# Early share of the interleaved NF4 dequantisation in the KV phase, with a tidy of the PSUM bank lists

A Trainium2 kernel in raw Bass, reviewed for correctness before it was run.

## The reference

~~~python
import numpy as np
import jax
import jax.numpy as jnp
def _softmax(x, axis=-1):
    return jax.nn.softmax(x, axis=axis)
def _gelu(x):
    return jax.nn.gelu(x, approximate=True)
def _silu(x):
    return jax.nn.silu(x)
def _sigmoid(x):
    return jax.nn.sigmoid(x)
def _layernorm(x, axis=-1, eps=1e-05):
    m = jnp.mean(x, axis=axis, keepdims=True)
    v = jnp.var(x, axis=axis, keepdims=True)
    return (x - m) / jnp.sqrt(v + eps)
def _scatter_add(tgt, idx, src, axis=0):
    return tgt.at[idx].add(src)
def _segment_sum(src, seg, n):
    return jax.ops.segment_sum(src, seg, n)
kernel_name = 'mk_xattn_ffn_d1_seqx_r8_1b8aec'
def setup_inputs(seed: int=0):
    np.random.seed(seed)
    _w = jnp.asarray
    def _rec_inputs():
        import jax
        import jax.numpy as jnp
        _rk = jax.random.key(seed)
        x = -0.0002928 + 1 * jax.random.normal(jax.random.fold_in(_rk, 1), (8, 128, 512), jnp.float32)
        _lenS = 128 - jax.random.randint(jax.random.fold_in(_rk, 7), (8,), 0, max(1, 128 // 4) + 1, jnp.int32)
        _lenS2 = 128 - jax.random.randint(jax.random.fold_in(_rk, 8), (8,), 0, max(1, 128 // 4) + 1, jnp.int32)
        _ctx_4096P = jax.random.normal(jax.random.fold_in(_rk, 11), (8, 16, 512), jnp.float32)
        _ctx_4096c = jax.random.dirichlet(jax.random.fold_in(_rk, 511), 0.3 * jnp.ones((16,), jnp.float32), (8, 128))
        _ctx_4096t = jnp.einsum('bsk,bkd->bsd', _ctx_4096c, _ctx_4096P)
        _ctx_4096t = _ctx_4096t * jax.lax.rsqrt(jnp.mean(jnp.square(_ctx_4096t)) + 1e-12) * 0.953939
        ctx_4096 = -2.8382e-05 + 0.999851 * (_ctx_4096t + 0.3 * jax.random.normal(jax.random.fold_in(_rk, 611), (8, 128, 512), jnp.float32))
        _validS = jnp.arange(128)[None, :] < _lenS[:, None]
        _validS2 = jnp.arange(128)[None, :] < _lenS2[:, None]
        _causal = jnp.tril(jnp.ones((128, 128), dtype=bool))
        mask_1x1xSxS2_ff0 = jnp.where(jnp.ones((1, 1, 128, 128), dtype=bool), 0.0, -1000000000.0).astype(jnp.float32)
        return (x, ctx_4096, mask_1x1xSxS2_ff0)
    x, ctx_4096, mask_1x1xSxS2_ff0 = _rec_inputs()
    def _L0_xattn_setup():
        import jax, jax.numpy as jnp
        import numpy as np
        NUM_HEADS = 32
        NUM_KV_HEADS = 8
        HEAD_DIM = 128
        HIDDEN = 512
        EPS = 1e-05
        def rmsnorm(x, w, eps=EPS):
            xf = x.astype(jnp.float32)
            var = jnp.mean(xf * xf, axis=-1, keepdims=True)
            return w * (xf * jax.lax.rsqrt(var + eps)).astype(x.dtype)
        key = jax.random.key(seed)
        ks = jax.random.split(key, 10)
        B, Q, KV = (1, 128, 6404)
        s = 1.0 / np.sqrt(HIDDEN)
        return {'hidden_states': jax.random.normal(ks[0], (B, Q, HIDDEN), jnp.float32), 'cross_attention_states': jax.random.normal(ks[1], (B, KV, HIDDEN), jnp.float32), 'attention_mask': jnp.zeros((B, 1, Q, KV), jnp.float32), 'q_proj_w': jax.random.normal(ks[2], (NUM_HEADS * HEAD_DIM, HIDDEN), jnp.float32) * s, 'k_proj_w': jax.random.normal(ks[3], (NUM_KV_HEADS * HEAD_DIM, HIDDEN), jnp.float32) * s, 'v_proj_w': jax.random.normal(ks[4], (NUM_KV_HEADS * HEAD_DIM, HIDDEN), jnp.float32) * s, 'o_proj_w': jax.random.normal(ks[5], (HIDDEN, NUM_HEADS * HEAD_DIM), jnp.float32) * s, 'q_norm_w': jnp.ones((HEAD_DIM,), jnp.float32), 'k_norm_w': jnp.ones((HEAD_DIM,), jnp.float32)}
    _L0_xattn_all = _L0_xattn_setup()
    _L0_xattn_in = {k: v for k, v in _L0_xattn_all.items() if k in ('q_proj_w', 'k_proj_w', 'v_proj_w', 'o_proj_w', 'q_norm_w', 'k_norm_w')}
    del _L0_xattn_all
    def _L0_ffn_setup():
        import jax, jax.numpy as jnp
        import numpy as np
        NF4_CODE = jnp.array([-1.0, -0.6961928009986877, -0.5250730514526367, -0.39491748809814453, -0.28444138169288635, -0.18477343022823334, -0.09105003625154495, 0.0, 0.07958029955625534, 0.16093020141124725, 0.24611230194568634, 0.33791524171829224, 0.44070982933044434, 0.5626170039176941, 0.7229568362236023, 1.0], dtype=jnp.float32)
        BLOCKSIZE = 64
        def nf4_quant_dequant(w):
            shape = w.shape
            flat = w.reshape(-1, BLOCKSIZE)
            absmax = jnp.max(jnp.abs(flat), axis=1, keepdims=True)
            normalized = flat / jnp.where(absmax == 0, 1.0, absmax)
            bounds = (NF4_CODE[:-1] + NF4_CODE[1:]) * 0.5
            idx = jnp.searchsorted(bounds, normalized)
            return (NF4_CODE[idx] * absmax).reshape(shape)
        key = jax.random.key(seed)
        k1, k2, k3, kx = jax.random.split(key, 4)
        D, H = (512, 1376)
        scale = 0.02
        w1 = jax.random.normal(k1, (H, D), jnp.float32) * scale
        w2 = jax.random.normal(k2, (H, D), jnp.float32) * scale
        w3 = jax.random.normal(k3, (D, H), jnp.float32) * scale
        x = jax.random.normal(kx, (2, 256, D), jnp.float32)
        return {'x': x, 'w1': w1, 'w2': w2, 'w3': w3}
    _L0_ffn_all = _L0_ffn_setup()
    _L0_ffn_in = {k: v for k, v in _L0_ffn_all.items() if k in ('w1', 'w2', 'w3')}
    del _L0_ffn_all
    return {'x': x, 'ctx_4096': ctx_4096, 'mask_1x1xSxS2_ff0': mask_1x1xSxS2_ff0, 'L0_xattn_q_proj_w': _L0_xattn_in['q_proj_w'], 'L0_xattn_k_proj_w': _L0_xattn_in['k_proj_w'], 'L0_xattn_v_proj_w': _L0_xattn_in['v_proj_w'], 'L0_xattn_o_proj_w': _L0_xattn_in['o_proj_w'], 'L0_xattn_q_norm_w': _L0_xattn_in['q_norm_w'], 'L0_xattn_k_norm_w': _L0_xattn_in['k_norm_w'], 'L0_ffn_w1': _L0_ffn_in['w1'], 'L0_ffn_w2': _L0_ffn_in['w2'], 'L0_ffn_w3': _L0_ffn_in['w3']}
def reference(x, ctx_4096, mask_1x1xSxS2_ff0, L0_xattn_q_proj_w, L0_xattn_k_proj_w, L0_xattn_v_proj_w, L0_xattn_o_proj_w, L0_xattn_q_norm_w, L0_xattn_k_norm_w, L0_ffn_w1, L0_ffn_w2, L0_ffn_w3):
    import jax
    import jax.numpy as jnp
    def _L0_xattn_ref(hidden_states, cross_attention_states, attention_mask, q_proj_w, k_proj_w, v_proj_w, o_proj_w, q_norm_w, k_norm_w):
        import jax, jax.numpy as jnp
        import numpy as np
        NUM_HEADS = 32
        NUM_KV_HEADS = 8
        HEAD_DIM = 128
        HIDDEN = 512
        EPS = 1e-05
        def rmsnorm(x, w, eps=EPS):
            xf = x.astype(jnp.float32)
            var = jnp.mean(xf * xf, axis=-1, keepdims=True)
            return w * (xf * jax.lax.rsqrt(var + eps)).astype(x.dtype)
        B, Q, _ = hidden_states.shape
        KV = cross_attention_states.shape[1]
        n_rep = NUM_HEADS // NUM_KV_HEADS
        q = (hidden_states @ q_proj_w.T).reshape(B, Q, NUM_HEADS, HEAD_DIM).transpose(0, 2, 1, 3)
        k = (cross_attention_states @ k_proj_w.T).reshape(B, KV, NUM_KV_HEADS, HEAD_DIM).transpose(0, 2, 1, 3)
        v = (cross_attention_states @ v_proj_w.T).reshape(B, KV, NUM_KV_HEADS, HEAD_DIM).transpose(0, 2, 1, 3)
        q = rmsnorm(q, q_norm_w)
        k = jnp.repeat(k, n_rep, axis=1)
        v = jnp.repeat(v, n_rep, axis=1)
        k = rmsnorm(k, k_norm_w)
        scale = 1.0 / np.sqrt(HEAD_DIM)
        scores = jnp.einsum('bhqd,bhkd->bhqk', q, k) * scale + attention_mask
        attn = jax.nn.softmax(scores.astype(jnp.float32), axis=-1).astype(q.dtype)
        out = jnp.einsum('bhqk,bhkd->bhqd', attn, v)
        out = out.transpose(0, 2, 1, 3).reshape(B, Q, NUM_HEADS * HEAD_DIM)
        return out @ o_proj_w.T
    def _L0_ffn_ref(x, w1, w2, w3):
        import jax, jax.numpy as jnp
        import numpy as np
        NF4_CODE = jnp.array([-1.0, -0.6961928009986877, -0.5250730514526367, -0.39491748809814453, -0.28444138169288635, -0.18477343022823334, -0.09105003625154495, 0.0, 0.07958029955625534, 0.16093020141124725, 0.24611230194568634, 0.33791524171829224, 0.44070982933044434, 0.5626170039176941, 0.7229568362236023, 1.0], dtype=jnp.float32)
        BLOCKSIZE = 64
        def nf4_quant_dequant(w):
            shape = w.shape
            flat = w.reshape(-1, BLOCKSIZE)
            absmax = jnp.max(jnp.abs(flat), axis=1, keepdims=True)
            normalized = flat / jnp.where(absmax == 0, 1.0, absmax)
            bounds = (NF4_CODE[:-1] + NF4_CODE[1:]) * 0.5
            idx = jnp.searchsorted(bounds, normalized)
            return (NF4_CODE[idx] * absmax).reshape(shape)
        dq1 = nf4_quant_dequant(w1)
        dq2 = nf4_quant_dequant(w2)
        dq3 = nf4_quant_dequant(w3)
        gate = jnp.einsum('bsd,hd->bsh', x, dq1)
        up = jnp.einsum('bsd,hd->bsh', x, dq2)
        h = jax.nn.silu(gate) * up
        return jnp.einsum('bsh,dh->bsd', h, dq3)
    x = x + _L0_xattn_ref(_layernorm(x, axis=-1), ctx_4096, mask_1x1xSxS2_ff0, L0_xattn_q_proj_w, L0_xattn_k_proj_w, L0_xattn_v_proj_w, L0_xattn_o_proj_w, L0_xattn_q_norm_w, L0_xattn_k_norm_w)
    x = x + _L0_ffn_ref(_layernorm(x, axis=-1), L0_ffn_w1, L0_ffn_w2, L0_ffn_w3)
    return x
_drawn_inputs = setup_inputs
def setup_inputs(seed=0):
    import zlib
    import numpy as np
    out = dict(_drawn_inputs(seed))
    spreads = {'L0_xattn_q_norm_w': (1.0, 0.2), 'L0_xattn_k_norm_w': (1.0, 0.2)}
    factors = {}
    for name, (base, spread) in spreads.items():
        noise = np.random.default_rng([zlib.crc32(name.encode()), seed]).standard_normal(out[name].shape)
        drawn = base * np.exp(spread * noise) if base else spread * noise
        out[name] = jnp.asarray(drawn.astype(out[name].dtype))
    for name, factor in factors.items():
        out[name] = (out[name] * factor).astype(out[name].dtype)
    return out
~~~

## The kernel before

This version passed the check below.

Parts that the change does not touch are left out, as marked.

~~~python
import concourse.bass as bass
from concourse import mybir
from contextlib import ExitStack
import numpy as np
F32 = mybir.dt.float32
F32R = mybir.dt.float32r
BF16 = mybir.dt.bfloat16
ALU = mybir.AluOpType
ACT = mybir.ActivationFunctionType
AX = mybir.AxisListType
P = 128
B = 8
S = 128
D = 512
KT = D // P
HD = 128
G = 8
J = 4
N = G * B
F = 1376
FT = F // P
FR = F - FT * P
TILES = FT + 1
EPS = 1e-5
LN_EPS = 1e-5
GC = D // HD
KV_SLABS = G // GC
KV_UNITS = 2 * KV_SLABS * B
CODE = np.array([-1.0, -0.6961928009986877, -0.5250730514526367, -0.39491748809814453,
                 -0.28444138169288635, -0.18477343022823334, -0.09105003625154495, 0.0,
                 0.07958029955625534, 0.16093020141124725, 0.24611230194568634, 0.33791524171829224,
                 0.44070982933044434, 0.5626170039176941, 0.7229568362236023, 1.0], np.float32)
BOUND = ((CODE[:-1] + CODE[1:]) * np.float32(0.5)).astype(np.float32)
ZERO = 7
BOUNDS = len(BOUND)
BLK = 64
FLAT = F * D // P
W3R = FLAT // F
COLS = FLAT + TILES * 2 * D
QC = 512
CHUNKS = -(-COLS // QC)
FIRST = COLS - (CHUNKS - 1) * QC
FQ = 6
FQ_STEP = 4
Q0 = CHUNKS - 3 * G - FQ
QF = CHUNKS - FQ
W3_CHUNKS = 1 + (FLAT - FIRST) // QC
assert FLAT % F == 0 and FIRST % BLK == 0 and (FLAT - FIRST) % QC == 0 and D == QC and Q0 % 3 == 0
ORDER = [7, 0, 8, 1, 9, 2, 10, 3, 11, 4, 12, 5, 13, 6, 14]
RING = 5
def build(nc, x, ctxT, mask, wqT, wkT, wvT, woT, qnw, knw, wff, out):
    dq_dram = nc.dram_tensor("dq_scratch", [P, COLS], F32).ap()
    v_dram = nc.dram_tensor("v_scratch", [G, P, B, HD], F32).ap()
    dq3 = dq_dram[:, 0:FLAT].rearrange("p (r h) -> p r h", r=W3R)
    wq_v = wqT.rearrange("(k p) n -> p k n", p=P)
    wk_v = wkT.rearrange("(k p) n -> p k n", p=P)
    wv_v = wvT.rearrange("(k p) n -> p k n", p=P)
    wo_v = woT.rearrange("(h p) n -> p h n", p=P)
    ctx_v = ctxT.rearrange("(k p) n -> p k n", p=P)
    es = ExitStack()
    with es:
        def sb(name, shape, dt=F32):
            return es.enter_context(nc.sbuf_tensor(name, shape, dt))
        def ps(name):
            return es.enter_context(nc.psum_tensor(name, [P, 512], F32))
        def sem(name):
            return es.enter_context(nc.semaphore(name))
        resid = sb("resid", [P, B, D])
        xT_hi = sb("xT_hi", [P, KT, B * S], F32R)
        xT_lo = sb("xT_lo", [P, KT, B * S], F32R)
        early = sb("early", [P, 2 * KT * B * S], F32R)
        ctx_hi = early[:, 0:KT * B * S].rearrange("p (k n) -> p k n", k=KT)
        ctx_lo = early[:, KT * B * S:].rearrange("p (k n) -> p k n", k=KT)
        wo_sb = early[:, 0:6144].rearrange("p (j l n) -> p j l n", j=6, l=2)
        o_hi_sb = early[:, 6144:7168].rearrange("p (r n) -> p r n", r=2)
        o_lo_sb = early[:, 7168:8192].rearrange("p (r n) -> p r n", r=2)
        hT_hi = early[:, 0:2048].rearrange("p (r n) -> p r n", r=2)
        hT_lo = early[:, 2048:4096].rearrange("p (r n) -> p r n", r=2)
        kT = sb("kT", [P, G, B * S])
        ring = sb("ring", [P, 2, 2, KT, 512], F32R)
        wT = ring[:, :, :, :, :].rearrange("p s l k n -> p s (l k n)")
        raw = sb("raw", [P, KT, 512])
        wo_raw = sb("wo_raw", [P, J, 512])
        v_sb = sb("v_sb", [P, B, HD])
        wqk = sb("wqk", [P, 1])
        qn_sb = sb("qn_sb", [P, 1])
        kn_sb = sb("kn_sb", [P, 1])
        mask_sb = sb("mask_sb", [P, S])
        ident = sb("ident", [P, P])
        neg_half = sb("neg_half", [P, B])
        hd_eps = sb("hd_eps", [P, J])
        ln_eps = sb("ln_eps", [P, 4])
        q_sb = sb("q_sb", [P, 2, 512])
        sq_sb = sb("sq_sb", [P, 512])
        qT_sb = sb("qT_sb", [P, 2, 512])
        sp_sb = sb("sp_sb", [P, 4, 512])
        s_sb = sp_sb[:, 0:2, :]
        p_sb = sp_sb[:, 2:4, :]
        pT_sb = sb("pT_sb", [P, 2, 512])
        ctx_raw = [wo_raw[:, :, :], sp_sb[:, :, :]]
        ssq = sb("ssq", [P, 4, J])
        var = sb("var", [P, J])
        ln_var_sb = sb("ln_var_sb", [P, B])
        rq = sb("rq", [P, 4, J])
        nmax = sb("nmax", [P, 2, J])
        psum_ = sb("psum_", [P, 2, J])
        rsum = sb("rsum", [P, 2, J])
        stats = sb("stats", [P, B, 6])
        mv = sb("mv", [P, B, 2])
        rstd = sb("rstd", [P, B])
        nf_raw = sb("nf_raw", [P, QC])
        nf_n = sb("nf_n", [P, 3, QC])
        nf_sign = sb("nf_sign", [P, RING, QC], BF16)
        nf_pos = sb("nf_pos", [P, QC])
        nf_neg = sb("nf_neg", [P, QC])
        nf_dq = sb("nf_dq", [P, QC])
        amax = sb("amax", [P, QC // BLK])
        safe = sb("safe", [P, 3, QC // BLK])
        rmax = sb("rmax", [P, QC // BLK])
        wn = kT[:, :, :].rearrange("p g n -> p (g n)")[:, 0:2 * 1536].rearrange("p (s c n) -> p s c n", s=2, c=3)
        side_sb = q_sb
        silu_sb = s_sb
        h_sb = p_sb
        proj_ps = [ps("proj_ps0"), ps("proj_ps1")]
        turn_ps = ps("turn_ps")
        s_ps = [ps("s_ps0"), ps("s_ps1")]
        pT_ps = ps("pT_ps")
        oT_ps = ps("oT_ps")
        attn_ps = ps("attn_ps")
        x_in, small_in, mask_in = sem("x_in"), sem("small_in"), sem("mask_in")
        ctx_in = [sem(f"ctx_in{b}") for b in range(B)]
        raw_in = [sem(f"raw_in{k}") for k in range(KT)]
        wo_in = [sem(f"wo_in{j}") for j in range(J)]
        v_in = [sem("v_in0"), sem("v_in1")]
        v_out = [sem("v_out0"), sem("v_out1")]
        nf_in, nf_out = sem("nf_in"), sem("nf_out")
        wn_in = [[sem(f"w{c + 1}_in{par}") for par in range(2)] for c in range(3)]
        y_out = sem("y_out")
        const_zero, const_set, const_done, wqk_done = (sem(n) for n in ("const_zero", "const_set", "const_done", "wqk_done"))
        ctx_hi_done, ctx_lo_done = sem("ctx_hi_done"), sem("ctx_lo_done")
        slab_hi, slab_lo = sem("slab_hi"), sem("slab_lo")
        wo_hi_done, wo_lo_done = sem("wo_hi_done"), sem("wo_lo_done")
        kv_ready, kv_squared, kv_ssq, kv_var, kv_rk = (sem(n) for n in ("kv_ready", "kv_squared", "kv_ssq", "kv_var", "kv_rk"))
        k_normed, k_turned, k_stored, v_copied = (sem(n) for n in ("k_normed", "k_turned", "k_stored", "v_copied"))
        ln_stats, ln_mv, ln_var, ln_rstd, ln_x, ln_turned, ln_hi, ln_lo = (
            sem(n) for n in ("ln_stats", "ln_mv", "ln_var", "ln_rstd", "ln_x", "ln_turned", "ln_hi", "ln_lo"))
        q_ready, q_copied, q_squared, q_ssq, q_var, q_rq = (
            sem(n) for n in ("q_ready", "q_copied", "q_squared", "q_ssq", "q_var", "q_rq"))
        qT_ready, qT_copied, s_ready, s_scaled, s_max, p_exp, p_rsum, p_normed = (
            sem(n) for n in ("qT_ready", "qT_copied", "s_ready", "s_scaled", "s_max", "p_exp", "p_rsum", "p_normed"))
        pT_ready, pT_copied, oT_ready, oT_hi, oT_lo, attn_ready, attn_added = (
            sem(n) for n in ("pT_ready", "pT_copied", "oT_ready", "oT_hi", "oT_lo", "attn_ready", "attn_added"))
        nf_amax, nf_safe, nf_rmax, nf_normed, nf_signed, nf_chained, nf_summed, nf_scaled = (
            sem(n) for n in ("nf_amax", "nf_safe", "nf_rmax", "nf_normed", "nf_signed", "nf_chained", "nf_summed", "nf_scaled"))
        w_turned, w_hi, w_lo, gate_ready, up_ready, silu_done, h_done, h_hi, h_lo, down_ready, down_added, side_copied, side_added = (
            sem(n) for n in ("w_turned", "w_hi", "w_lo", "gate_ready", "up_ready", "silu_done", "h_done",
                             "h_hi", "h_lo", "down_ready", "down_added", "side_copied", "side_added"))
        block = es.enter_context(nc.Block())
        def wait(eng, s, count):
            if not isinstance(count, int) or count > 0:
                eng.wait_ge(s, count)
        def live(n):
            return not isinstance(n, int) or 0 <= n < N
        def wo_part(l, g, j):
            return wo_sb[:, 2 + j, l, :] if j >= 2 else wo_sb[:, (g % 2) * 2 + j, l, :]
        def ctx_batch(b):
            return ctx_raw[b // 4][:, :, b % 4 * S:(b % 4 + 1) * S]
        def slab_slot(m):
            return ring[:, m % 2, :, :, :]
        def heads(ap):
            return ap.rearrange("p (j n) -> p j n", j=J)
        def kv_kind(c):
            return c // B, c % B, c < KV_SLABS * B
        kv_ps = [proj_ps[0], proj_ps[1], s_ps[0], s_ps[1]]
        wT_ps = [turn_ps, pT_ps]
        down_ps = [oT_ps, attn_ps]
        def x_ps(n):
            if n < B:
                return (oT_ps, attn_ps)[n % 2]
            return kv_ps[n - B] if n < B + 4 else (oT_ps, attn_ps, proj_ps[1], s_ps[1])[n % 4]
        def x_rows(n):
            return qT_sb[:, n % 2, :] if n < B or n % 4 < 2 else q_sb[:, n % 2, :]
        SIDE = (3, 7)
        ADDED = [m for m in range(B) if m not in SIDE]
        LAST_ADD = len(ADDED) * (TILES - 1)
        def down_bank(t, m):
            banks = [oT_ps, attn_ps, turn_ps, pT_ps]
            return banks[m % 4] if isinstance(t, int) and t == TILES - 1 else banks[m % 2]
        def n_par(s, lag):
            return (s - lag) % 2
        def has_tile(t):
            return not isinstance(t, int) or 0 <= t < TILES
        def has_side(t):
            return not isinstance(t, int) or 0 <= t < TILES - 1
        def rows_of(t):
            return FR if isinstance(t, int) and t == TILES - 1 else P
        def wT_part(par, c, l, M):
            at = 2048 * l + 512 * c
            return wT[:, par, at:at + KT * M].rearrange("p (k m) -> p k m", k=KT)
        def by_row(ap):
            return ap.rearrange("p (n r) -> p r n", r=W3R)
        def w3_part(par, l, M):
            at = 2048 * l + 1024
            return wT[0:M, par, at:at + D]
        def chunk_ap(tensor, q):
            if isinstance(q, int) and q == 0:
                return tensor[:, 0:FIRST]
            return tensor[:, bass.ds((q - 1) * QC + FIRST, QC)]
        def cols_of(q):
            return FIRST if isinstance(q, int) and q == 0 else QC
        def early_bounds(c, lead):
            if c < NF_UNIT:
                return []
            lo, hi = (lead + (Q0 * BOUNDS + AHEAD) * (c + i - NF_UNIT) // (KV_UNITS - NF_UNIT) for i in range(2))
            return [divmod(n, BOUNDS) for n in range(0 if c == NF_UNIT else lo, hi)]
        NF_UNIT = 4
        WO_STEP = {0: [0], 1: [1], 3: [2, 3]}
        CUTS = [0, 2, 4, 6, 8, 10, 12, 14, 15, 17, 19, 21, 22, 24, 26, 28, 29, 30, 33, 35, 37, 39, 41, 43, 45]
        LEAD = 3
        AHEAD = 10
        def bounds_in(g, s, part, lead):
            if isinstance(g, int) and g >= G:
                return []
            lo, hi = (CUTS[3 * s + part + i] + lead for i in range(2))
            if isinstance(g, int) and g == 0:
                lo = max(lo, AHEAD + lead)
            end = 3 * BOUNDS if isinstance(g, int) and g == G - 1 else hi
            return [divmod(n, BOUNDS) for n in range(lo, min(hi, end))]
        @block.sync
        def _(sp):
            def load_slab(m, src):
                for k in range(KT):
                    wait(sp, slab_lo, (m - 1) * KT + k + 1)
                    sp.dma_start(raw[:, k, :], src[:, k, :]).then_inc(raw_in[k], 16)
            def load_wo(g):
                for j in range(J):
                    wait(sp, wo_lo_done, (g - 1) * J + j + 1)
                    sp.dma_start(wo_raw[:, j, :], wo_v[:, g * J + j, :]).then_inc(wo_in[j], 16)
            def load_v(g, half):
                wait(sp, oT_ready, g * B - (4 if half == 0 else 0))
                sp.dma_start(v_sb[:, 4 * half:4 * half + 4, :], v_dram[g, :, 4 * half:4 * half + 4, :])\
                    .then_inc(v_in[half], 16)
            def nf_load(q):
                wait(sp, nf_normed, q)
                sp.dma_start(nf_raw[:, 0:cols_of(q)], chunk_ap(wff, q)).then_inc(nf_in, 16)
            def nf_store(q):
                wait(sp, nf_scaled, q + 1)
                sp.dma_start(chunk_ap(dq_dram, q), nf_dq[:, 0:cols_of(q)]).then_inc(nf_out, 16)
            kv_src = [wk_v[:, :, 0:512], wk_v[:, :, 512:1024], wv_v[:, :, 0:512], wv_v[:, :, 512:1024]]
            def load_ctx(b):
                sp.dma_start(ctx_batch(b), ctx_v[:, :, b * S:(b + 1) * S]).then_inc(ctx_in[b], 16)
            load_ctx(0)
            load_slab(0, kv_src[0])
            for b in range(1, 4):
                load_ctx(b)
            sp.dma_start(qn_sb[:, :], qnw.rearrange("(p a) -> p a", a=1)).then_inc(small_in, 16)
            sp.dma_start(kn_sb[:, :], knw.rearrange("(p a) -> p a", a=1)).then_inc(small_in, 16)
            for b in range(4, B):
                load_ctx(b)
            nf_load(0)
            load_slab(1, kv_src[1])
            sp.dma_start(resid[:, :, :], x.rearrange("b s d -> s b d")).then_inc(x_in, 16)
            sp.dma_start(mask_sb[:, :], mask[0, 0, :, :]).then_inc(mask_in, 16)
            nf_load(1)
            load_slab(2, kv_src[2])
            load_slab(3, kv_src[3])
            nf_load(2)
            nf_store(0)
            load_slab(4, wq_v[:, :, 0:512])
            nf_load(3)
            nf_store(1)
            sp.wait_ge(ctx_lo_done, B)
            def body(g, last):
                q = Q0 + 3 * g
                nf_load(q + 1)
                load_wo(g)
                if not last:
                    load_slab(5 + g, wq_v[:, :, bass.ds((g + 1) * 512, 512)])
                if isinstance(g, int) and g == 0:
                    for p in range(2):
                        sp.wait_ge(v_out[p], 16 * KV_SLABS * B // 2)
                load_v(g, 0)
                nf_store(q - 1)
                load_v(g, 1)
                nf_load(q + 2)
                nf_store(q)
                if not last:
                    nf_load(q + 3)
                nf_store(q + 1)
            body(0, False)
            with sp.Fori(1, G - 1) as g:
                body(g, False)
            body(G - 1, True)
            sp.wait_ge(s_ready, N)
            def load_part(t, par, M, c):
                wait(sp, w_turned, 3 * (t - 2) + c + 1)
                if c < 2:
                    sp.wait_ge(nf_out, 16 * (W3_CHUNKS + 2 * t + c + 1))
                    sp.dma_start(wn[0:M, par, c, :], dq_dram[0:M, bass.ds(t * (2 * D) + (FLAT + c * D), D)])\
                        .then_inc(wn_in[c][par], 16)
                else:
                    sp.wait_ge(nf_out, 16 * W3_CHUNKS)
                    sp.dma_start(wn[:, par, 2, 0:KT * M].rearrange("p (r m) -> p r m", r=W3R),
                                 dq3[:, :, bass.ds(t * P, M)]).then_inc(wn_in[c][par], 16)
            def ffn(t, par, quantise):
                if quantise:
                    nf_load(t + (QF - FQ_STEP))
                    nf_store(t + (QF - FQ_STEP - 1))
                if has_tile(t):
                    load_part(t, par, rows_of(t), 1)
                if has_tile(t + 1):
                    load_part(t + 1, 1 - par, rows_of(t + 1), 0)
                    load_part(t + 1, 1 - par, rows_of(t + 1), 2)
            load_part(0, 0, P, 0)
            load_part(0, 0, P, 2)
            for t in range(FQ_STEP):
                ffn(t, t % 2, False)
            with sp.Fori(FQ_STEP // 2, (FQ_STEP + FQ) // 2 - 1) as tt:
                for par in range(2):
                    ffn(tt * 2 + par, par, True)
            for t in range(FQ_STEP + FQ - 2, FQ_STEP + FQ):
                ffn(t, t % 2, True)
            nf_store(CHUNKS - 1)
            load_part(TILES - 1, (TILES - 1) % 2, FR, 1)
            for m in range(B):
                sp.wait_ge(down_added, LAST_ADD + m + 1)
                sp.dma_start(out[m, :, :], resid[:, m, :]).then_inc(y_out, 16)
            sp.wait_ge(y_out, 16 * B)
        def in_phase0(g, s, lag):
            return isinstance(g, int) and g == 0 and s - lag in (0, 1)
        def at(g, s, lag):
            return g + (s - lag) // B, (s - lag) % B, B * g + s - lag
        @block.tensor
        def _(pe):
            def turn(bank, src, cols, rows=P):
                for k in range(len(src)):
                    mm = pe.transpose(bank[0:cols, k * rows:(k + 1) * rows], src[k], ident[0:rows, 0:rows])
                return mm
            def three_pass(bank, pairs):
                for n, (a_hi, a_lo, b_hi, b_lo) in enumerate(pairs):
                    pe.matmul(bank, a_hi, b_hi, start=(n == 0), stop=False)
                    pe.matmul(bank, a_hi, b_lo, start=False, stop=False)
                    mm = pe.matmul(bank, a_lo, b_hi, start=False, stop=(n == len(pairs) - 1))
                return mm
            def tokens(ap, k, b):
                return ap[:, k, b * S:(b + 1) * S]
            def kv(c):
                m, b, _ = kv_kind(c)
                if m == 0:
                    pe.wait_ge(ctx_lo_done, b + 1)
                if c > 0:
                    pe.wait_ge(slab_lo, KT * (m + 1))
                if 4 <= c < KV_SLABS * B + 4:
                    pe.wait_ge(k_normed, c - 3)
                elif c >= 4:
                    pe.wait_ge(v_copied, c - 3 - KV_SLABS * B)
                pairs = [(tokens(ctx_hi, k, b), tokens(ctx_lo, k, b), slab_slot(m)[:, 0, k, :], slab_slot(m)[:, 1, k, :])
                         for k in range(KT)]
                if c > 0:
                    three_pass(kv_ps[c % 4][:, :], pairs).then_inc(kv_ready, 1)
                    return
                for k, (a_hi, a_lo, b_hi, b_lo) in enumerate(pairs):
                    pe.wait_ge(slab_lo, k + 1)
                    pe.matmul(kv_ps[0][:, :], a_hi, b_hi, start=(k == 0), stop=False)
                    pe.matmul(kv_ps[0][:, :], a_hi, b_lo, start=False, stop=False)
                    mm = pe.matmul(kv_ps[0][:, :], a_lo, b_hi, start=False, stop=(k == KT - 1))
                mm.then_inc(kv_ready, 1)
            def turn_k(c):
                pe.wait_ge(k_normed, c + 1)
                wait(pe, k_stored, c)
                turn(turn_ps, [q_sb[:, c % 2, j * HD:(j + 1) * HD] for j in range(J)], P).then_inc(k_turned, 1)
            def turn_x(n):
                pe.wait_ge(ln_x, n + 1)
                if B <= n < B + 2:
                    pe.wait_ge(q_squared, N)
                elif B + 2 <= n < B + 4:
                    pe.wait_ge(s_scaled, N)
                elif n == B + 4:
                    pe.wait_ge(oT_lo, N)
                elif n == B + 5:
                    pe.wait_ge(attn_added, N)
                elif n >= B + 6:
                    pe.wait_ge(ln_lo, B + 4)
                if n < B:
                    wait(pe, ln_lo, n - 1)
                turn(x_ps(n), [x_rows(n)[:, k * P:(k + 1) * P] for k in range(KT)], P).then_inc(ln_turned, 1)
            def queries(g, s):
                gg, b, n = at(g, s, 0)
                if live(n):
                    pe.wait_ge(slab_lo, KT * (2 * KV_SLABS + gg + 1))
                    wait(pe, q_squared, n - 1)
                    if isinstance(n, int) and n < 2:
                        pe.wait_ge(v_copied, KV_SLABS * B - 3 + n)
                    if isinstance(n, int) and n < B:
                        pe.wait_ge(ln_lo, n + 1)
                    slab = ring[:, gg % 2, :, :, :]
                    three_pass(proj_ps[n_par(s, 0)][:, :], [
                        (tokens(xT_hi, k, b), tokens(xT_lo, k, b), slab[:, 0, k, :], slab[:, 1, k, :])
                        for k in range(KT)]).then_inc(q_ready, 1)
            pe.wait_ge(const_done, 1)
            for c in range(KV_UNITS):
                if c >= KV_UNITS - 2:
                    queries(0, c - KV_UNITS + 2)
                kv(c)
                if 0 <= c - 3 < KV_SLABS * B:
                    turn_k(c - 3)
                if 0 <= c - 17 < B:
                    turn_x(c - 17)
            def step(g, s):
                _, _, n = at(g, s, 3)
                if live(n):
                    pe.wait_ge(p_normed, n + 1)
                    wait(pe, pT_copied, n)
                    turn(pT_ps, [p_sb[:, n_par(s, 3), j * S:(j + 1) * S] for j in range(J)], P).then_inc(pT_ready, 1)
                def project(heads_of):
                    gg, _, n = at(g, s, 4)
                    if not live(n):
                        return
                    if heads_of[0] == 0:
                        pe.wait_ge(oT_lo, n + 1)
# ... lines 421 to 423 left out
                    for j in heads_of:
# ... lines 425 to 427 left out
                        w_hi_, w_lo_ = (wo_part(l, gg, j) for l in range(2))
                        pe.matmul(attn_ps[:, :], oh, w_hi_, start=(j == 0), stop=False)
                        pe.matmul(attn_ps[:, :], oh, w_lo_, start=False, stop=False)
                        mm = pe.matmul(attn_ps[:, :], ol, w_hi_, start=False, stop=(j == J - 1))
                    if heads_of[-1] == J - 1:
                        mm.then_inc(attn_ready, 1)
# ... lines 434 to 443 left out
                if live(n):
# ... lines 445 to 447 left out
                    if isinstance(n, int) and n == 0:
                        pe.wait_ge(ln_lo, B)
                    pe.matmul(oT_ps[:, :], v_sb[:, b, :], pT_sb[:, n_par(s, 3), :], start=True, stop=True)\
                        .then_inc(oT_ready, 1)
                gg, b, n = at(g, s, 1)
# ... lines 453 to 551 left out
        def _(act):
# ... lines 553 to 627 left out
            def step(g, s):
# ... lines 629 to 656 left out
                if live(n):
                    act.wait_ge(oT_ready, n + 1)
                    wait(act, attn_ready, n - 1)
                    if isinstance(n, int) and n == 0:
                        act.wait_ge(kv_ready, KV_UNITS)
                    act.activation(o_hi_sb[:, n_par(s, 3), :], oT_ps[:, :], ACT.Copy).then_inc(oT_hi, 1)
                signs(1)
                signs(2)
# ... lines 665 to 744 left out
        def _(dve):
# ... lines 746 to 847 left out
            def step(g, s):
# ... lines 849 to 862 left out
                if live(n):
                    dve.wait_ge(attn_ready, n + 1)
                    wait(dve, attn_added, n)
                    dve.tensor_tensor(resid[:, b, :], resid[:, b, :], attn_ps[:, :], ALU.add).then_inc(attn_added, 1)
                if mine and s in WO_STEP:
                    for j in WO_STEP[s]:
# ... lines 869 to 879 left out
                if live(n):
                    r = n_par(s, 3)
                    dve.wait_ge(oT_hi, n + 1)
                    dve.tensor_tensor(o_lo_sb[:, r, :], oT_ps[:, :], o_hi_sb[:, r, :], ALU.subtract).then_inc(oT_lo, 1)
                _, _, n = at(g, s, 1)
                if live(n):
# ... lines 886 to 1143 left out
_OUT = ((B, S, D), "float32")
def kernel(**inputs):
# ... lines 1146 to 1167 left out
    for name, v in laid.items():
        v = _np.ascontiguousarray(v)
        arrays[f"in_{name}"] = v
        args.append(nc.dram_tensor(f"in_{name}", v.shape, _mybir.dt.from_np(v.dtype), kind="ExternalInput").ap())
    out = nc.dram_tensor("out_0", _OUT[0], _mybir.dt.from_np(_np.dtype(_OUT[1])), kind="ExternalOutput").ap()
# ... lines 1173 to 1176 left out
~~~

## The change

The kernel hides the NF4 dequantisation of the FFN weights behind attention by interleaving sign steps on the Activation engine with chain steps, in a fixed order. The change moves two more bounds of chunk 3 from the first attention group into the KV projection phase, which relieves the first steps of group 0. It also drops the bank list `down_ps`, whose role `down_bank` now fills.

~~~diff
--- before.py
+++ after.py
@@ -172,9 +172,8 @@
         def kv_kind(c):
             return c // B, c % B, c < KV_SLABS * B
         kv_ps = [proj_ps[0], proj_ps[1], s_ps[0], s_ps[1]]
         wT_ps = [turn_ps, pT_ps]
-        down_ps = [oT_ps, attn_ps]
         def x_ps(n):
             if n < B:
                 return (oT_ps, attn_ps)[n % 2]
             return kv_ps[n - B] if n < B + 4 else (oT_ps, attn_ps, proj_ps[1], s_ps[1])[n % 4]
@@ -216,9 +215,9 @@
         NF_UNIT = 4
         WO_STEP = {0: [0], 1: [1], 3: [2, 3]}
         CUTS = [0, 2, 4, 6, 8, 10, 12, 14, 15, 17, 19, 21, 22, 24, 26, 28, 29, 30, 33, 35, 37, 39, 41, 43, 45]
         LEAD = 3
-        AHEAD = 10
+        AHEAD = 12
         def bounds_in(g, s, part, lead):
             if isinstance(g, int) and g >= G:
                 return []
             lo, hi = (CUTS[3 * s + part + i] + lead for i in range(2))
~~~

## The check

The check is the build for the chip, then a run in the instruction-level simulator with its race detector on. The run must end, and the outputs must be finite and agree with the reference within bounds. The ways it can end:

A. it passes
B. a data race: two accesses to the same memory (SBUF, PSUM or DRAM) that nothing orders, a PSUM bank conflict among them
C. a semaphore race: a wait that different increments can meet, or an increment or clear that is not ordered with a wait and can change what the wait sees
D. deadlock or hang: instructions wait on each other for ever, whether the build finds the cycle, the simulator stops, or the run times out
E. NaN or inf turns up in an output or on the way
F. wrong values: finite, but they differ from the reference by more than the check allows
G. a read of memory that was never written or still holds another tile's data, or an access out of bounds
H. the build refuses the kernel: no space, an operand or instruction that the hardware rules do not allow, or a check of the builder such as low-precision accumulation
I. the chip stops the program with an error

## The review, before the run

**Constants.** `FLAT` is 5504, `TILES` 11 and `COLS` 16768, so `CHUNKS` is 33, `FIRST` 384, `Q0` 3 and `QF` 27. `KV_UNITS` is 32 and `BOUNDS` 15. The early total goes from 55 to 57 chain steps. Signs run `LEAD = 3` further, to 58 before and 60 now.

**Hand-over between phases.** Early chains now cover n = 0..56 and early signs n = 0..59. In group 0, `lo = max(lo, AHEAD + lead)` restarts chains at relative 12 (absolute 57) and signs at relative 15 (absolute 60). No bound is lost or done twice. `CUTS` has an edge at 12, so chains resume at s=2, part 0. Signs resume at `CUTS[6] + 3 = 15`, in the same part. Parts that become empty are empty Python ranges, as s=0 already was.

**Chunk reach.** The last early sign is `divmod(59, 15) = (3, 14)`. Chunk 4 is not touched early, and its load still sits in `body(0)` behind `wait(sp, nf_normed, q)`. An `AHEAD` of 13 would have pulled in chunk 4. From s=2 on, the sequence is identical to the old one, including the end of chunk 3 and `nf_store(3)`.

**Spread over the units.** With k = c - 4, the old share was `55*k//28`, which is 2k-1 for k = 1..27. The new share is `57*k//28`, which is 2k up to k = 27 and then 57.
- Unit 4 signs 0..4, exactly `RING = 5`, so no slot is reused there.
- In units 5..30 the last sign is 2k+4. It needs chain 2k-1 to free its slot, which is the last chain of the previous unit. The old spread had the same slack.
- Unit 31 is new in kind, with chains 54, 55, 56 and signs 57, 58, 59. Sign 59 reuses the slot of 54, so the Activation engine now needs a chain from the same unit.
- This can stall for ever only if the vector engine, before chain 54, waits on Activation work placed after sign 59.
- Unit 31 is a V unit, so it has no K square or norm exchange. The x-turns end at c = 24.
- The remaining candidate is the query work for n = 0 and 1, near units 30 and 31. It would deadlock only if the two engines placed it on opposite sides of their bounds.
- A three-wide part already exists in steady state: `CUTS` 30→33 at s=5, part 2, where sign 35 needs chain 30 of the same part.

**Chunk transitions.** Chains 14/15 and 44/45 now share a unit. The old spread had 29/30 together in unit 19, so a transition inside a unit is already handled. Sign 30, the first of chunk 2, moves from unit 18 to unit 17. The SP queues `nf_load(2)` after `load_slab(3)`, which needs the slab 2 splits. Those need only the first eight KV units, so the data can be there in time. Where chunk 2 is normalised is not shown, which leaves a small ordering risk.

**SP queue.** The order of `nf_load` and `nf_store` is unchanged. Early chunk ends (14, 29, 44) come in the same unit or one earlier, so `nf_store(0)` and `nf_store(1)` do not wait on later work.

**Buffers.** `nf_n` and `safe` have three slots. Chunk 3 reuses the slot of chunk 0 in both versions, and no fourth chunk is live early. The `nf_sign` reuse distance is unchanged. `nf_pos`, `nf_neg` and `nf_dq` see the same sequence of operations, so ordering by cumulative semaphore counts carries over.

**PSUM.** Removing `down_ps` moves no bank. `down_bank` names `oT_ps` and `attn_ps` itself, and no visible line uses the list. A hidden use would be a NameError when the kernel is built.

**Numerics, shapes, memory.** The same instructions run on the same operands. Only their place in the instruction streams changes, and no size grows.

**Least trusted place:** unit 31, where sign 59 waits on chain 54 of the same unit.

Chances: A 0.77, B 0.03, C 0.01, D 0.13, E 0.005, F 0.015, G 0.01, H 0.025, I 0.005.

Forecast: A.

## The result

The version passed the check.

## An earlier try

An earlier version of this change failed with a data race:

~~~text
RaceCondition: Single-core race (core 0)
WRITE(nf_dq) without proper synchronization with prior op READ(nf_dq) that updates nf_out to 64, but this WRITE only waited on nf_out >= 48. The prior op is SDMA packets on HWDGE queue of SP (qSPDynamicHW) engines 0,1,2,3,4,5,6,7,8,9,10,11,12,13,14,15 (#51 on engine 0).
Prior Instruction I-135 :  SP DMACopy wait:S[nf_scaled]>=4 out=[dt.float32@dq_scratch_set+1408:[[16768, 128], [1, 512]]] in=[dt.float32@nf_dq_set:[[512, 128], [1, 512]]] queue=qSPDynamicHW mode=Copy oob_is_err=True cce_op=AluOpType.bypass single_packet=False ant_dge_precooked=True  update:S[nf_out]+=16
Current Instruction I-7340 :  PL TensorTensor wait:S[nf_out]>=48 out=[dt.float32@nf_dq_set:[[512, 128], [1, 512]]] in=[dt.float32@nf_pos_set:[[512, 128], [1, 512]], dt.float32@nf_neg_set:[[512, 128], [1, 512]]] op=AluOpType.add  update:S[nf_summed]++1
~~~

From that version to this one:

~~~diff
--- before.py
+++ after.py
@@ -167,19 +167,18 @@
             return ctx_raw[b // 4][:, :, b % 4 * S:(b % 4 + 1) * S]
         def slab_slot(m):
             return ring[:, m % 2, :, :, :]
         def heads(ap):
             return ap.rearrange("p (j n) -> p j n", j=J)
         def kv_kind(c):
             return c // B, c % B, c < KV_SLABS * B
         kv_ps = [proj_ps[0], proj_ps[1], s_ps[0], s_ps[1]]
         wT_ps = [turn_ps, pT_ps]
-        down_ps = [oT_ps, attn_ps]
         def x_ps(n):
             if n < B:
                 return (oT_ps, attn_ps)[n % 2]
             return kv_ps[n - B] if n < B + 4 else (oT_ps, attn_ps, proj_ps[1], s_ps[1])[n % 4]
         def x_rows(n):
             return qT_sb[:, n % 2, :] if n < B or n % 4 < 2 else q_sb[:, n % 2, :]
         SIDE = (3, 7)
         ADDED = [m for m in range(B) if m not in SIDE]
         LAST_ADD = len(ADDED) * (TILES - 1)
@@ -211,19 +210,19 @@
         def early_bounds(c, lead):
             if c < NF_UNIT:
                 return []
             lo, hi = (lead + (Q0 * BOUNDS + AHEAD) * (c + i - NF_UNIT) // (KV_UNITS - NF_UNIT) for i in range(2))
             return [divmod(n, BOUNDS) for n in range(0 if c == NF_UNIT else lo, hi)]
         NF_UNIT = 4
         WO_STEP = {0: [0], 1: [1], 3: [2, 3]}
         CUTS = [0, 2, 4, 6, 8, 10, 12, 14, 15, 17, 19, 21, 22, 24, 26, 28, 29, 30, 33, 35, 37, 39, 41, 43, 45]
         LEAD = 3
-        AHEAD = 15
+        AHEAD = 12
         def bounds_in(g, s, part, lead):
             if isinstance(g, int) and g >= G:
                 return []
             lo, hi = (CUTS[3 * s + part + i] + lead for i in range(2))
             if isinstance(g, int) and g == 0:
                 lo = max(lo, AHEAD + lead)
             end = 3 * BOUNDS if isinstance(g, int) and g == G - 1 else hi
             return [divmod(n, BOUNDS) for n in range(lo, min(hi, end))]
         @block.sync
~~~

## Which parts matter

Each of these was run through the same check:

- the change without its part at lines 176 to 176 (from `down_ps = [oT_ps, attn_ps]`) of the kernel before: passed the check
- the change without its part at lines 220 to 220 (from `AHEAD = 10`) of the kernel before: passed the check

## Why

The passing run rests on two numbers: where the early work stops, and where group 0 picks it up again.

**No bound lost or doubled.** `early_bounds` hands out `Q0 * BOUNDS + AHEAD` = 45 + 12 = 57 chains (0..56) and, with `LEAD = 3`, 60 signs (0..59). Group 0 restarts at `lo = max(lo, AHEAD + lead)`, which is relative 12 for chains (absolute 57) and 15 for signs (absolute 60). Both sides read the same `AHEAD`, so they meet exactly. Changing the number on one side only would skip bounds or do them twice (not run).

**The end of chunk 3 stays in group 0.** The chains of chunk 3 are 45..59, and its last chain is relative 14. With `AHEAD = 12`, relative 12..14 remain. They fall at s=2 through the `CUTS` ranges [12, 14) and [14, 15). From there on, the listed bounds of group 0 are the same as with `AHEAD = 10`.

**What the earlier try shows.** With `AHEAD = 15` all 60 chains of chunks 0..3 were early, so group 0 had no chain of chunk 3 left. Signs also reached 62, into chunk 4.
- The race is on `nf_dq`. The prior store writes at column 1408 = 384 + 2 × 512, which is chunk 3. It waits `nf_scaled>=4` and raises `nf_out` to 64.
- The later Pool add rewrites `nf_dq` after waiting only for `nf_out>=48`, three stores.
- With one `nf_dq` buffer, 48 is the count proper to the sum of chunk 3 and 64 the count for chunk 4. An add carrying chunk 3's count therefore came after chunk 3's store.
- A likely reading is that the chunk-end work of chunk 3 was issued again, or under the wrong chunk number, once its last bound had moved to the other side of the hand-over. The Pool code does not appear above, so this is an inference.

Between that version and the passing one only `AHEAD` and the unused list differ. The list alone decides nothing: keeping it with `AHEAD = 12` passed, and removing it with `AHEAD = 10` passed. So the value of `AHEAD` decides. Values 13 and 14 were not run, and the exact limit is not settled.

**Sign ring, `RING = 5`.** For k = c − 4 up to 26, unit c has signs 2k+3 and 2k+4 (unit 4 has 0..4). From k = 1 on, the last one reuses the slot of chain 2k−1, which belongs to the previous unit. Unit 31 has chains 54..56 and signs 57..59, so sign 59 needs chain 54 of the same unit. The run ended, so this wait is met. A wait before chain 54, on the engine that runs the chain (its code is not printed), for Activation work placed after sign 59 would have closed a cycle (not run).

**Loads.** The last early sign is `divmod(59, 15)` = (3, 14), so no early sign needs chunk 4. Chunks 0..3 are loaded before `body(0)`; chunk 4 is loaded by `nf_load(q + 1)` inside it.

**The removed list.** `down_bank` names `oT_ps` and `attn_ps` itself. A remaining use of `down_ps` on a path the build executes would have raised a NameError; the build passed.

The evidence does not show whether the earlier dequantisation saves any time.

## On a chip

The simulator pass does not show that moving the work saves time on a chip. The Trainium skill's SBUF page says that a VectorE instruction with two SBUF inputs and a GpSimd instruction that reads SBUF contend for a shared port that is locked exclusively, and the tool message shows a Pool add reading two SBUF tensors; no chip timing is shown.

## The review in hindsight

The forecast was right. The deciding step was the hand-over count: "No bound is lost or done twice", followed by "From s=2 on, the sequence is identical to the old one, including the end of chunk 3 and `nf_store(3)`". The second is the property the earlier try lost at `AHEAD = 15`. The work on unit 31 was also sound: sign 59 does need chain 54 of the same unit, and the run shows the wait is met. The build confirmed that `down_ps` had no remaining use on a path it executes.

One real gap is in the limits it drew. It named 13 as the value that reaches chunk 4, through the signs, and put its second-largest chance on a hang. It did not ask what happens when the last chain of chunk 3 moves into the early phase. For `nf_dq` it said that "ordering by cumulative semaphore counts carries over". That is true at 12, but on the reading above it holds because the chunk end stays in group 0, and the review did not tie the two together. The failure seen at a larger value was a data race on that buffer; the 0.03 the review gave that letter was for this version, which passed.

## What to carry to other kernels

When work moves across the border between a prologue and a loop, find the unit that closes a chunk and check on which side of the border it falls. In the runs here, moving two bounds passed, while moving the whole rest of the chunk, with three signs of the next, made a writer wait for 48 where 64 was due. For a single buffer that is stored and rewritten, check that each writer waits for every store issued before it. Then count ring slots in the unit where rounding gives an extra item.
